# A change to a kernel

A Trainium2 kernel in raw Bass. Each change is traced through the code before it is run; then its result is given, and at the end why.

## The kernel

This version passes the check below. Parts that the changes do not touch are left out, as marked.

~~~python
from contextlib import ExitStack
import concourse.bass as bass
from concourse import mybir
F32 = mybir.dt.float32
F32R = mybir.dt.float32r
I32 = mybir.dt.int32
ALU = mybir.AluOpType
ACT = mybir.ActivationFunctionType
P = 128
D = 128
QUAD = 32
J = P // QUAD
BANK = 512
BLOCK = 2
WIDE = BLOCK * P
E_RING = 8
X_SLOTS = 2
HOT_RING = 3
# ... lines 19 to 27 stand in the diff
    out = []
    for i, x in enumerate(positions):
        if out and x == out[-1][1] + out[-1][2]:
            out[-1][2] += 1
        else:
            out.append([i, x, 1])
    return out
def dlrm_kernel(nc, dense, ids, id_columns, tables, w1, b1, w2, b2, w3, out):
    B = dense.shape[0]
    TILES = B // P
    F = len(tables)
    V = F + 1
    C = V - 1
    PAIRS = V * C // 2
    N1, N2 = w2.shape
    M1, M2 = N1 // P, N2 // P
    CH = 3
    PC = PAIRS // CH
    assert PC * CH == PAIRS and PC <= P and sum(GROUPS) == TILES and B == P * TILES
    NH = len(HOT)
    BLOCKS = TILES // BLOCK
    assert len(HOT_TABLES) == BLOCKS and max(HOT_TABLES) == NH
    chunks = [tables[f].shape[0] // KR for f in HOT]
    assert all(tables[f].shape[0] == KR * n for f, n in zip(HOT, chunks))
    chunk_at = [sum(chunks[:i]) for i in range(NH + 1)]
    kinds = sorted(set(chunks))
    row_at = {n: sum(kinds[:k]) for k, n in enumerate(kinds)}
    slot_of = [sorted(HOT).index(f) for f in HOT]
    units = [(n, range(i, min(i + 2, HOT_TABLES[n]))) for n in range(BLOCKS) for i in range(0, HOT_TABLES[n], 2)]
    UNITS = len(units)
    units_to = [sum(m < n for m, _ in units) for n in range(BLOCKS + 1)]
    hot_groups, steps = [], []
    for u, (n, pair) in enumerate(units):
        for half, i in enumerate(pair):
            for c in range(0, chunks[i], HOT_WIDE):
                w = min(HOT_WIDE, chunks[i] - c)
                steps += [(len(hot_groups), k) for k in range(w)]
                hot_groups.append((u, half, i, c, w))
    STEPS, HOTS = len(steps), len(hot_groups)
    hots_to = [sum(x[0] < u for x in hot_groups) for u in range(UNITS + 1)]
    steps_to = [sum(chunks[i] for _, pair in units[:u] for i in pair) for u in range(UNITS + 1)]
    low_pieces = [(i, x, min(x + BANK, chunks[i] * D)) for i in range(NH) for x in range(0, chunks[i] * D, BANK)]
    lows_to = [sum(i < n for i, _, _ in low_pieces) for n in range(NH + 1)]
    first_use = {}
    for a, (u, half, i, c, w) in enumerate(hot_groups):
        first_use.setdefault(i, a)
    members = []
    for t in range(TILES):
# ... lines 76 to 81 stand in the diff
        ring_rows[k % E_RING] += len(m) - (0 in m)
        gathers_by.append(ring_rows[k % E_RING])
    XW = P * V
    first_pair = [g * C - g * (g - 1) // 2 for g in range(V)]
# ... lines 86 to 154 stand in the diff
            return ctx.enter_context(nc.sbuf_tensor(name, shape, dt))
        def sem(name):
            return ctx.enter_context(nc.semaphore(name))
        ident = sb("ident", [P, P])
        ids_sb = sb("ids_sb", [P, TILES * F], I32)
        row_of_i = sb("row_of_i", [P, sum(kinds)], I32)
        rows_in = sb("rows_in", [P, E_RING, GATHER_GROUP, D])
        vecs = sb("vecs", [P, X_SLOTS, XW])
        tab_hi = sb("tab_hi", [P, chunk_at[NH], D], F32R)
        tab_lo = sb("tab_lo", [P, chunk_at[NH], D], F32R)
        id_rows = sb("id_rows", [P, ID_RING, 2 * WIDE], I32)
        hots = sb("hots", [P, HOT_RING, HOT_WIDE, WIDE], F32R)
        picked = sb("picked", [P, 2, NH, WIDE])
        gram = sb("gram", [P, C * BLOCK * QUAD])
        pairs_row = sb("pairs_row", [P, J, PAIRS])
        pairs_col = sb("pairs_col", [P, CH, BLOCK, J, QUAD])
        dense_col = sb("dense_col", [P, 3, BLOCK, P])
        w1_dense = sb("w1_dense", [P, N1])
        w1_pairs = sb("w1_pairs", [P, CH, N1])
        w2_sb = sb("w2_sb", [P, M1, N2])
        w3_sb = sb("w3_sb", [P, M2])
        b1_sb = sb("b1_sb", [P, M1])
        b2_sb = sb("b2_sb", [P, M2])
        hidden = sb("hidden", [P, M1 + M2, WIDE])
        y_sb = sb("y_sb", [P, TILES])
        h1, h2 = hidden[:, 0:M1, :], hidden[:, M1:M1 + M2, :]
        flat = {"hidden": hidden[:, :, :].rearrange("p m n -> p (m n)"), "gram": gram[:, :],
                "w2": w2_sb[:, :, :].rearrange("p m n -> p (m n)"), "vecs1": vecs[:, 1, :],
                "pairs_row": pairs_row[:, :, :].rearrange("p j n -> p (j n)"),
                "w1_pairs": w1_pairs[:, :, :].rearrange("p c n -> p (c n)")}
        rooms = [("hidden", 0), ("gram", 0), ("w2", 0), ("vecs1", 0), ("vecs1", 1), ("vecs1", 2), ("pairs_row", 0),
                 ("w1_pairs", 0), ("hidden", 0), ("pairs_row", 0)][:NH]
        room_of = [name for name, _ in rooms]
        last_in = {name: max(i for i in range(NH) if room_of[i] == name) for name in room_of}
        stage = [flat[name][0:KR, n * chunks[i] * D:(n + 1) * chunks[i] * D] for i, (name, n) in enumerate(rooms)]
        w1_second = flat["hidden"][:, M1 * WIDE:M1 * WIDE + N1]
        assert M2 * WIDE == N1
        turn_ps = ctx.enter_context(nc.psum_tensor("turn_ps", [P, BANK], F32))
        gram_ps = [ctx.enter_context(nc.psum_tensor(f"gram_ps{i}", [P, BANK], F32)) for i in range(2)]
        mlp_ps = [ctx.enter_context(nc.psum_tensor(f"mlp_ps{i}", [P, BANK], F32)) for i in range(2)]
        pick_ps = [ctx.enter_context(nc.psum_tensor(f"pick_ps{i}", [P, BANK], F32)) for i in range(2)]
        row_of = ctx.enter_context(nc.psum_tensor("row_of", [P, sum(kinds)], F32))
        ids_landed = sem("ids_landed")
        landed = [sem(f"landed{s}") for s in range(E_RING)]
        dense_landed = [sem(f"dense_landed{s}") for s in range(2)]
        table_landed = [sem(f"table_landed{i}") for i in range(NH)]
        id_rows_landed = [sem(f"id_rows_landed{s}") for s in range(ID_RING)]
        weights_landed = sem("weights_landed")
# ... lines 203 to 205 left out
        gram_zero = sem("gram_zero")
# ... lines 207 to 209 left out
        table_lo = sem("table_lo")
        turned = sem("turned")
        turn_taken = sem("turn_taken")
        picks_placed = sem("picks_placed")
        hot_made = sem("hot_made")
        hot_used = sem("hot_used")
        pick_taken = sem("pick_taken")
        gram_done = sem("gram_done")
# ... lines 218 to 220 left out
        y_stored = sem("y_stored")
        WEIGHT_LOADS = 2 + CH + 4
        block = ctx.enter_context(nc.Block())
        def wait_taken(eng, number):
            eng.wait_ge(bank_taken[number % 2], number // 2 + 1)
        def slot_vecs(t):
            return vecs[:, t % X_SLOTS, :].rearrange("p (s v) -> p s v", v=V)
        def gram_of(g):
            return gram[:, 0:C * GROUPS[g] * QUAD].rearrange("p (f k q) -> p f k q", f=C, q=QUAD)
        def unit_ids(u):
            n, pair = units[u]
            lo, hi = sorted((HOT[pair[0]], HOT[pair[-1]]))
            return id_columns[lo:hi + 1:max(1, hi - lo), n * WIDE:(n + 1) * WIDE]
# ... lines 234 to 242 stand in the diff
            eng.dma_start(stage[i][KR_A:KR, :], rows[KR_A:KR, :]).then_inc(table_landed[i], 16)
        @block.sync
        def _(sp):
            sp.dma_start(ids_sb[:, :], ids.rearrange("(p t) f -> p (t f)", t=TILES)).then_inc(ids_landed, 16)
            def load_dense(t):
                k = group_at[t]
                if k >= E_RING:
                    sp.wait_ge(turned, k - E_RING + 1)
                sp.dma_start(rows_in[:, k % E_RING, 0, :],
                             dense.rearrange("(p t) d -> t p d", t=TILES)[t]).then_inc(dense_landed[t % 2], 16)
            def load_ids(u):
                if u >= ID_RING:
                    sp.wait_ge(hot_made, hots_to[u - ID_RING + 1])
                m = len(units[u][1])
# ... lines 257 to 262 stand in the diff
            load_ids(1)
            load_table(sp, 3)
            load_ids(2)
            load_table(sp, 5)
            load_table(sp, 6)
# ... lines 268 to 274 stand in the diff
            load_ids(4)
            sp.dma_start(w1_dense[:, :], w1[0:D, :]).then_inc(weights_landed, 16)
            sp.dma_start(w3_sb[:, :], w3.rearrange("(k p) n -> p (k n)", p=P),
                         allow_slow_non_contiguous=True).then_inc(weights_landed, 16)
            sp.dma_start(b1_sb[:, :], b1.rearrange("(k p) -> p k", p=P),
                         allow_slow_non_contiguous=True).then_inc(weights_landed, 16)
            sp.dma_start(b2_sb[:, :], b2.rearrange("(k p) -> p k", p=P),
                         allow_slow_non_contiguous=True).then_inc(weights_landed, 16)
            sp.wait_ge(table_lo, lows_to[last_in["w2"] + 1])
            sp.dma_start(w2_sb[:, :, :], w2.rearrange("(k p) n -> p k n", p=P)).then_inc(weights_landed, 16)
# ... lines 285 to 300 stand in the diff
        @block.gpsimd
        def _(pool):
            nc.gpsimd.memset(ident[:, :], 0.0).then_inc(row_of_made, 1)
            pool.wait_ge(row_of_made, 1)
            nc.gpsimd.affine_select(out=ident[:, :], in_=ident[:, :], compare_op=ALU.not_equal, fill=1.0, base=0,
                                    pattern=[[-1, P]], channel_multiplier=1).then_inc(ident_ready, 1)
            for n in kinds:
                nc.gpsimd.iota(row_of_i[:, row_at[n]:row_at[n] + n], [[1, n]], base=0,
                               channel_multiplier=n).then_inc(row_of_made, 1)
            pool.wait_ge(ids_landed, 16)
            for t in range(TILES):
                for g, group in enumerate(members[t]):
                    k = group_at[t] + g
                    if k >= E_RING:
                        pool.wait_ge(turned, k - E_RING + 1)
                    for i, pos in enumerate(group):
# ... lines 317 to 319 left out
                        nc.gpsimd.indirect_dma_start(
                            rows_in[:, k % E_RING, i, :], None, tables[f],
                            bass.IndirectOffsetOnAxis(ap=ids_sb[:, t * F + f:t * F + f + 1], axis=0),
                        ).then_inc(landed[k % E_RING], 16)
        @block.tensor
        def _(pe):
            def take_bank(number):
                if number >= 2:
                    wait_taken(pe, number - 2)
                return number % 2
            def turn(t, g):
                k = group_at[t] + g
                pe.wait_ge(landed[k % E_RING], 16 * gathers_by[k])
                if g == 0:
                    pe.wait_ge(dense_landed[t % 2], 16 * (t // 2 + 1))
                if k >= 1:
                    pe.wait_ge(turn_taken, k)
                for i in range(len(members[t][g])):
# ... lines 338 to 370 stand in the diff
                                              flat[:, s * V + 1:(s + 1) * V], flat[:, s * V:s * V + C],
                                              start=True, stop=True)
                if q == QUAD // 2 - 1:
                    mm.then_inc(gram_done, 1)
            def rows(g, fill):
                w = GROUPS[g] * QUAD
                per = P // w
                if fill[0] == 0:
                    pe.wait_ge(gram_taken, 2 * (g_last[g] + 1))
                if g == 0 and fill[0] == 0:
                    pe.wait_ge(table_lo, lows_to[NH])
                b = take_bank(use_at["rows", g, fill])
                for i, f in enumerate(fill[::per]):
                    n = min(per, fill[-1] + 1 - f)
                    mm = nc.tensor.transpose(mlp_ps[b][0:n * w, i * P:(i + 1) * P],
                                             gram[:, f * w:(f + n) * w], ident[:, :])
                mm.then_inc(bank_full[b], 1)
            def pairs(g, c):
                w = GROUPS[g] * QUAD
                if c == 0:
                    wait_taken(pe, use_at["rows", g, FILLS[-1]])
                    wait_taken(pe, use_at["rows", g, FILLS[-2]])
                b = take_bank(use_at["pairs", g, c])
                for j in range(J):
                    mm = nc.tensor.transpose(mlp_ps[b][0:PC, j * w:(j + 1) * w],
                                             pairs_row[0:w, j, c * PC:(c + 1) * PC], ident[0:w, 0:w])
                mm.then_inc(bank_full[b], 1)
            def layer1(g, m):
                n = GROUPS[g] * P
                if g == 0 and m == 0:
                    pe.wait_ge(w1_added, 1)
                    pe.wait_ge(weights_landed, 16 * WEIGHT_LOADS)
                if m == 0:
                    pe.wait_ge(turn_taken, group_at[g_last[g]] + 1)
                    wait_taken(pe, use_at["pairs", g, CH - 1])
                    wait_taken(pe, use_at["pairs", g, CH - 2])
                b = take_bank(use_at["layer1", g, m])
                nc.tensor.matmul(mlp_ps[b][:, 0:n], w1_dense[:, m * P:(m + 1) * P],
                                 dense_col[:, g % 3, 0:GROUPS[g], :].rearrange("p k s -> p (k s)"),
                                 start=True, stop=False)
                for c in range(CH):
                    mm = nc.tensor.matmul(
                        mlp_ps[b][:, 0:n], w1_pairs[0:PC, c, m * P:(m + 1) * P],
                        pairs_col[0:PC, c, 0:GROUPS[g], :, :].rearrange("p k j q -> p (k j q)"),
                        start=False, stop=(c == CH - 1))
                mm.then_inc(bank_full[b], 1)
            def layer2(g, m):
                n = GROUPS[g] * P
                b = take_bank(use_at["layer2", g, m])
                for k in range(M1):
                    wait_taken(pe, use_at["layer1", g, k])
                    mm = nc.tensor.matmul(mlp_ps[b][:, 0:n], w2_sb[:, k, m * P:(m + 1) * P], h1[:, k, 0:n],
                                          start=(k == 0), stop=(k == M1 - 1))
                mm.then_inc(bank_full[b], 1)
            def layer3(g, _):
                b = take_bank(use_at["layer3", g, 0])
                for m in range(M2):
                    wait_taken(pe, use_at["layer2", g, m])
                for k in range(GROUPS[g]):
                    for m in range(M2):
# ... lines 431 to 451 stand in the diff
            number = use_at["rows", g, fill]
            b = number % 2
            eng.wait_ge(bank_full[b], number // 2 + 1)
            for k, f in enumerate(fill):
                i, n = divmod(k, per)
                src = mlp_ps[b][n * w:(n + 1) * w, i * P:(i + 1) * P].rearrange("p (j v) -> p j v", j=J)
                op = copy(pairs_row[0:w, :, first_pair[f]:first_pair[f] + C - f], src[:, :, f:C])
            op.then_inc(bank_taken[b], 1)
        @block.vector
        def _(dve):
            def bank_ready(number):
                dve.wait_ge(bank_full[number % 2], number // 2 + 1)
                return number % 2
            def low_half(i, _):
                dve.wait_ge(table_landed[i], 32)
                low = tab_lo[0:KR, chunk_at[i]:chunk_at[i + 1], :].rearrange("p c d -> p (c d)")
                for n in range(lows_to[i], lows_to[i + 1]):
                    _, x, y = low_pieces[n]
                    dve.wait_ge(hi_shown, n + 1)
                    nc.vector.tensor_tensor(low[:, x:y], stage[i][:, x:y], mlp_ps[n % 2][0:KR, 0:y - x],
                                            ALU.subtract).then_inc(table_lo, 1)
            def hot(a):
                u, half, i, c, w = hot_groups[a]
                if a == hots_to[u]:
                    dve.wait_ge(id_rows_landed[u % ID_RING], 16 * (u // ID_RING + 1))
                if a >= HOT_RING:
                    dve.wait_ge(hot_used, a - HOT_RING + 1)
                at = id_half(u, half) * WIDE
                row = row_at[chunks[i]] + c
                nc.vector.tensor_tensor(
                    hots[0:KR, a % HOT_RING, 0:w, :],
                    id_rows[0:KR, u % ID_RING, at:at + WIDE].unsqueeze(1).to_broadcast([KR, w, WIDE]),
                    row_of[0:KR, row:row + w].unsqueeze(2).to_broadcast([KR, w, WIDE]),
                    ALU.is_equal).then_inc(hot_made, 1)
            def take_products(t, h):
                g = group_of[t]
                k = t - g_first[g]
                dve.wait_ge(gram_done, 2 * t + h + 1)
                nc.vector.tensor_copy(
                    gram_of(g)[:, :, k, QUAD // 2 * h:QUAD // 2 * (h + 1)],
                    gram_ps[h][:, 0:QUAD // 2 * C].rearrange("p (q f) -> p f q", f=C),
                ).then_inc(gram_taken, 1)
            def rows(g, fill):
                if rows_on_dve(fill):
                    take_rows(dve, nc.vector.tensor_copy, g, fill)
            def pairs(g, c):
                w = GROUPS[g]
                b = bank_ready(use_at["pairs", g, c])
                nc.vector.tensor_copy(
# ... lines 501 to 514 stand in the diff
                        share[name](x, y)
            dve.wait_ge(row_of_made, 1 + len(kinds))
            nc.vector.tensor_copy(row_of[:, :], row_of_i[:, :]).then_inc(row_of_ready, 1)
            for h in range(2):
                nc.vector.memset(gram_ps[h][:, :], 0.0).then_inc(gram_zero, 1)
            dve.wait_ge(row_of_ready, 1)
            low_half(0, 0)
# ... lines 522 to 535 stand in the diff
                act.wait_ge(table_landed[i], 32)
                high = tab_hi[0:KR, chunk_at[i]:chunk_at[i + 1], :].rearrange("p c d -> p (c d)")
                nc.scalar.copy(high, stage[i]).then_inc(table_hi, 1)
                act.wait_ge(table_hi, i + 1)
                for n in range(lows_to[i], lows_to[i + 1]):
                    _, x, y = low_pieces[n]
                    if n >= 2:
                        act.wait_ge(table_lo, n - 1)
                    nc.scalar.copy(mlp_ps[n % 2][0:KR, 0:y - x], high[:, x:y]).then_inc(hi_shown, 1)
            def take_pick(u):
                n, pair = units[u]
                act.wait_ge(hot_used, hots_to[u + 1])
                if n >= 2:
                    act.wait_ge(picks_placed, BLOCK * (n - 1))
                a, b = slot_of[pair[0]], slot_of[pair[-1]]
                assert b >= a
# ... lines 552 to 569 stand in the diff
                for i, pos, n in runs(members[t][g]):
                    op = nc.scalar.copy(slot[:, :, pos:pos + n],
                                        turn_ps[:, i * P:(i + n) * P].rearrange("p (v s) -> p s v", v=n))
# ... lines 573 to 580 stand in the diff
                    at = slot_of[HOT.index(features[i])]
                    op = nc.scalar.copy(slot_vecs(t)[:, :, pos:pos + m],
                                        picked[:, n % 2, at:at + m, k * P:(k + 1) * P].rearrange("p v s -> p s v"))
                if which[-1] == units_to[n + 1] - units_to[n] - 1:
                    op.then_inc(picks_placed, 1)
            def rows(g, fill):
                if not rows_on_dve(fill):
                    if g == 0:
                        act.wait_ge(table_lo, lows_to[last_in["pairs_row"] + 1])
                    take_rows(act, nc.scalar.copy, g, fill)
            def bank_ready(number):
                act.wait_ge(bank_full[number % 2], number // 2 + 1)
                return number % 2
            def layer1(g, m):
                n = GROUPS[g] * P
                if g == 0 and m == 0:
                    act.wait_ge(table_lo, lows_to[last_in["hidden"] + 1])
                    act.wait_ge(weights_landed, 16 * WEIGHT_LOADS)
                    act.wait_ge(w1_added, 1)
                b = bank_ready(use_at["layer1", g, m])
                nc.scalar.activation(h1[:, m, 0:n], mlp_ps[b][:, 0:n], ACT.Relu,
                                     bias=b1_sb[:, m:m + 1]).then_inc(bank_taken[b], 1)
            def layer2(g, m):
                n = GROUPS[g] * P
                b = bank_ready(use_at["layer2", g, m])
                nc.scalar.activation(h2[:, m, 0:n], mlp_ps[b][:, 0:n], ACT.Relu,
                                     bias=b2_sb[:, m:m + 1]).then_inc(bank_taken[b], 1)
            def layer3(g, _):
                b = bank_ready(use_at["layer3", g, 0])
# ... lines 610 to 616 stand in the diff
                        share[name](x, y)
            for i in ACT_LOADS:
# ... lines 619 to 639 stand in the diff
    from concourse.bass_utils import run_bass_kernel_spmd
    nc = bacc.Bacc("TRN2", target_bir_lowering=False, num_devices=1)
    arrays = {}
    def dram_in(name, a):
        a = np.ascontiguousarray(a)
        arrays[name] = a
        return nc.dram_tensor(name, a.shape, mybir.dt.from_np(a.dtype), kind="ExternalInput").ap()
    ids = np.asarray(inputs["ids"])
    B, F = ids.shape
    tiles = B // P
    dense = dram_in("dense", inputs["r_dense_features"])
    ids_ap = dram_in("ids", ids)
# ... lines 652 to 658 left out
~~~

## The check

Each version is built for the chip and then run in the instruction-level simulator with its race detector on. The run must end, and the outputs must be finite and agree with the reference within bounds. A version can fail by a data race, a semaphore race, a deadlock, NaN or inf, wrong values, a read of memory that it has not written, or a refusal by the build. The simulator fills memory that was never written with NaN and refuses most reads of bytes that still belong to an earlier tile.

## Change 1, to the kernel above

~~~diff
--- before.py
+++ after.py
@@ -19,9 +19,13 @@
 HOT_WIDE = 4
 ID_RING = 3
 GATHER_GROUP = 4
+HOT_STEP = 0.295
+LATE = 0.4
+REST, AHEAD = 195.0, 10.0
+TABLE_AT = (6.0, 3.1)
 ACT_LOADS = [0, 2, 4]
 HOT = [0, 7, 8, 10, 15, 22, 23, 24, 6]
-HOT_TABLES = [8, 8, 8, 9, 8, 9, 8, 9]
+HOT_TABLES = [8, 8, 9, 8, 9, 8, 9, 9]
 GROUPS = [2, 2, 2, 2, 2, 2, 2, 1, 1]
 KR, KR_A = 125, 112
 def runs(positions):
@@ -76,6 +80,7 @@
         arrive = [0] + [f + 1 for f in range(F) if f not in HOT[:HOT_TABLES[t // BLOCK]]]
         members.append([arrive[g:g + GATHER_GROUP] for g in range(0, len(arrive), GATHER_GROUP)])
     group_at = [sum(len(m) for m in members[:t]) for t in range(TILES)]
+    group_of_turn = [(t, g) for t in range(TILES) for g in range(len(members[t]))]
     ring_rows = [0] * E_RING
     gathers_by = []
     for k, m in enumerate(m for tile in members for m in tile):
@@ -86,69 +91,186 @@
     g_first = [sum(GROUPS[:g]) for g in range(len(GROUPS))]
     g_last = [g_first[g] + GROUPS[g] - 1 for g in range(len(GROUPS))]
     group_of = [g for g, w in enumerate(GROUPS) for _ in range(w)]
-    BURSTS = 4
-    AHEAD = 1
-    def steps_after(t, i):
-        n, k = divmod(t * BURSTS + i + 1 + AHEAD, BLOCK * BURSTS)
-        here, then = steps_to[units_to[min(n + 1, BLOCKS)]], steps_to[units_to[min(n + 2, BLOCKS)]]
-        return here + (then - here) * k // (BLOCK * BURSTS)
-    def mixed(picks, others):
-        out = []
-        for n, piece in enumerate(others):
-            out += [piece] + picks[-(-len(picks) * n // len(others)):-(-len(picks) * (n + 1) // len(others))]
-        return out if others else list(picks)
-    TURN_AFTER = [0, 1, 1, 2, 3, 3]
+    QUARTERS = 4
     ROWS_FILL = 8
     FILLS = [range(r, min(r + ROWS_FILL, C)) for r in range(0, C, ROWS_FILL)]
-    rows_of = lambda g: [("rows", g, r) for r in FILLS]
     rows_on_dve = lambda fill: (FILLS.index(fill) - len(FILLS)) % 2 == 1
-    pairs_of = lambda g: [("pairs", g, c) for c in range(CH)]
-    layer1_of = lambda g: [("layer1", g, m) for m in range(M1)]
-    layer2_of = lambda g: [("layer2", g, m) for m in range(M2)]
-    layer3_of = lambda g: [("layer3", g, 0)]
-    after = {(t, i): [] for t in range(TILES) for i in range(BURSTS)}
-    before = {t: [] for t in range(TILES + 1)}
-    late = {part: [] for part in ("layer1", "layer2", "layer3")}
-    for i in range(HOT_TABLES[1], NH):
-        after[0, 1 + 2 * (i - HOT_TABLES[1])] += [("table", i, 0)]
-    after[2, 0] += [("w1_add", 0, 0)]
-    for g, e in enumerate(g_last[:-1]):
-        after[e + 1, 0] += rows_of(g)[:2]
-        after[e + 1, 1] += rows_of(g)[2:]
-        after[e + 1, 2] += pairs_of(g)[:1]
-        after[e + 1, 3] += pairs_of(g)[1:]
-        layers = layer1_of(g) + layer2_of(g) + layer3_of(g)
-        start, end = BURSTS * (e + 2), BURSTS * (g_last[g + 1] + 1) + 2
-        for n, part in enumerate(layers):
-            t, i = divmod(start + (end - start) * n // len(layers), BURSTS)
-            if t < TILES:
-                after[t, i].append(part)
+    row_pieces = [[("rows", g, r) for r in FILLS] + [("pairs", g, c) for c in range(CH)] for g in range(len(GROUPS))]
+    layer_pieces = [[("layer1", g, m) for m in range(M1)] + [("layer2", g, m) for m in range(M2)] + [("layer3", g, 0)]
+                    for g in range(len(GROUPS))]
+    def planned():
+        order, put = [], {}
+        pe, act, dve, pool = 8.0, 8.0, 3.0, 3.5
+        bank_free, banks = [0.0, 0.0], 0
+        rest = 0.0
+        turn_free, gram_free, pick_free = 0.0, [0.0, 0.0], [0.0, 0.0]
+        landed, turned, hot_at, done = [], [], {}, {}
+        turns = [(t, g) for t in range(TILES) for g in range(len(members[t]))]
+        prods = [(t, i) for t in range(TILES) for i in range(QUARTERS)]
+        rows, layers = [x for g in row_pieces for x in g], [x for g in layer_pieces for x in g]
+        picks = list(range(HOTS))
+        to_place = [(t, x) for t in range(TILES)
+                    for x in ([range(0, units_to[t // BLOCK + 1] - units_to[t // BLOCK])] if t % BLOCK else
+                              [range(0, units_to[t // BLOCK + 1] - units_to[t // BLOCK] - 1),
+                               range(units_to[t // BLOCK + 1] - units_to[t // BLOCK] - 1,
+                                     units_to[t // BLOCK + 1] - units_to[t // BLOCK])])]
+        if True:
+            to_place = [(0, range(x, x + 1)) for x in range(units_to[1])] + [x for x in to_place if x[0] > 0]
+        def append(piece, at):
+            order.append(piece)
+            put[piece] = at
+        def shown(i):
+            return TABLE_AT[0] + TABLE_AT[1] * i
+        def low(i, dve, act):
+            for _ in range(lows_to[i + 1] - lows_to[i]):
+                dve = max(dve, act) + 0.65
+            return dve
+        def high(i, act):
+            return max(act, shown(i)) + 1.04 + 0.3 * (lows_to[i + 1] - lows_to[i])
+        lo_at = {}
+        for i in range(2):
+            act = high(i, act)
+            if i == 0:
+                dve = low(0, dve, act)
+                for a in range(HOT_RING):
+                    dve += hot_groups[a][4] * HOT_STEP + 0.05
+                    hot_at[a] = dve
             else:
-                late[part[0]].append(part)
-    g = len(GROUPS) - 1
-    before[TILES] = (mixed(late["layer1"], rows_of(g)) + mixed(late["layer2"], pairs_of(g))
-                     + mixed(late["layer3"], layer1_of(g)) + layer2_of(g) + layer3_of(g))
-    def between(t, i):
-        picks = [("pick", t, s) for s in range(steps_after(t, i - 1), steps_after(t, i))]
-        turns = [("turn", t + 1, g) for g in range(len(members[t + 1])) if TURN_AFTER[g] == i
-                 ] if t + 1 < TILES else []
-        return mixed(picks, mixed(after[t, i], turns))
-    def at_first():
-        out = []
-        n = steps_after(0, -1)
-        table_after = {chunk_at[i] - 3 * HOT_WIDE: i for i in range(2, HOT_TABLES[1])}
-        assert max(table_after) < n
-        for s in range(n):
-            out.append(("pick", 0, s))
-            out += [("table", table_after[s], 0)] if s in table_after else []
-            out += [("turn", 0, g) for g in range(len(members[0]))
-                    if s + 1 == n * (4 * len(members[0]) + 6 * (g + 1)) // (10 * len(members[0]))]
-        return out
+                dve = low(1, dve, act)
+            lo_at[i] = dve
+        w1_waits = True
+        while prods or layers or picks or rows:
+            k = len(landed)
+            while k < len(turns) and (k < E_RING or k - E_RING < len(turned)):
+                t, g = turns[k]
+                pool = max(pool, turned[k - E_RING] if k >= E_RING else 0.0) + 1.247 * len([x for x in members[t][g] if x])
+                landed.append(pool + 2.2)
+                k += 1
+            while to_place:
+                t, x = to_place[0]
+                u = units_to[t // BLOCK] + x[-1]
+                if ("took", u) not in done or t >= X_SLOTS and ("products", t - X_SLOTS, QUARTERS - 1) not in put:
+                    break
+                append(("place", t, x), act)
+                act = max(act, done["took", u], done[("products", t - X_SLOTS)] if t >= X_SLOTS else 0.0) + 0.25 + 0.3 * len(x)
+                done["placed", t] = act
+                to_place.pop(0)
+            ready = []
+            if len(turned) < len(landed):
+                t, g = turns[len(turned)]
+                old = group_of[t] - 3
+                if (t < X_SLOTS or ("products", t - X_SLOTS, QUARTERS - 1) in put) and \
+                        (g or old < 0 or ("layer1", old, M1 - 1) in put):
+                    ready.append((max(landed[len(turned)] + LATE, turn_free), 0, ("turn", t, g)))
+            if prods:
+                t, i = prods[0]
+                last = group_at[t] + len(members[t]) - 1
+                g = group_of[t]
+                if len(turned) > last and not any(x[0] == t for x in to_place) and \
+                        (i != 1 or t != g_first[g] or g == 0 or row_pieces[g - 1][len(FILLS) - 1] in put):
+                    ready.append((max(done["turn", last], done["placed", t], gram_free[i // 2] if i % 2 == 0 else 0.0), 1,
+                                  ("products", t, i)))
+            if rows:
+                piece = rows[0]
+                g, n = piece[1], row_pieces[piece[1]].index(piece)
+                free = bank_free[banks % 2]
+                if ("table", NH - 1, 0) in put and ("products", g_last[g], QUARTERS - 1) in put and (
+                        n != len(FILLS) or g == 0 or ("layer1", g - 1, M1 - 1) in put):
+                    if n == 0:
+                        free = max(free, done["taken", g_last[g]])
+                    if n == len(FILLS):
+                        free = max(free, done["rows", g])
+                    ready.append((free, 2, piece))
+            if layers:
+                piece = layers[0]
+                g = piece[1]
+                free = bank_free[banks % 2]
+                if row_pieces[g][-1] in put:
+                    need = {"layer1": ("pairs", g), "layer2": ("layer1", g), "layer3": ("layer2", g)}[piece[0]]
+                    ready.append((max(free, done[need]), 3, piece))
+            if picks:
+                a = picks[0]
+                u, half, i, c, w = hot_groups[a]
+                n = units[u][0]
+                ends = a + 1 == hots_to[u + 1]
+                if (not ends or n < 2 or all(x[0] >= BLOCK * (n - 1) for x in to_place)) and i in lo_at:
+                    at = max(hot_at[a], lo_at[i] if first_use[i] == a else 0.0)
+                    if a == hots_to[u]:
+                        at = max(at, pick_free[u % 2])
+                    n, part = divmod(BLOCKS * (rest + AHEAD) / REST, 1)
+                    n = min(int(n), BLOCKS)
+                    here, then = (hots_to[units_to[min(x, BLOCKS)]] for x in (n + 1, n + 2))
+                    due = a < here + (then - here) * part
+                    was_pick = bool(order) and [x for x in order if x[0] not in ("place", "table")][-1:] and \
+                        [x for x in order if x[0] not in ("place", "table")][-1][0] == "pick"
+                    ready.append((at, 4 if was_pick or not due else -1, ("pick", 0, a)))
+            assert ready, (order[-20:], to_place[:3])
+            now = [x for x in ready if x[0] <= pe + 0.05]
+            at, _, piece = min(now, key=lambda x: x[1]) if now else min(ready, key=lambda x: x[0])
+            name, x, y = piece
+            pe = max(pe, at)
+            append(piece, pe)
+            began = pe
+            if name == "turn":
+                turns_n = len(members[x][y])
+                pe += 0.107 * turns_n + 0.05
+                turned.append(pe)
+                act = max(act, pe) + (0.27 if y == 0 else 0.0) + 0.2 + 0.13 * turns_n + 0.15 * (len(runs(members[x][y])) - 1)
+                turn_free = done["turn", group_at[x] + y] = act
+            elif name == "products":
+                pe += 0.78
+                prods.pop(0)
+                if y % 2:
+                    dve = gram_free[y // 2] = max(dve, pe) + 0.6
+                    done["taken", x] = dve
+                done["products", x] = pe
+            elif name == "pick":
+                u, half, i, c, w = hot_groups[y]
+                pe += 0.242 * w
+                picks.pop(0)
+                if y + HOT_RING < HOTS:
+                    dve = max(dve, pe) + hot_groups[y + HOT_RING][4] * HOT_STEP + 0.05
+                    hot_at[y + HOT_RING] = dve
+                if y + 1 == hots_to[u + 1]:
+                    act = max(act, pe) + 0.6
+                    done["took", u] = pick_free[u % 2] = act
+                for i in range(2, NH):
+                    if first_use[i] == y + HOT_RING:
+                        append(("table", i, 0), act)
+                        act = high(i, act)
+                        dve = low(i, dve, act)
+                        lo_at[i] = dve
+            else:
+                b = banks % 2
+                banks += 1
+                wide = GROUPS[x] / 2
+                if name == "rows":
+                    pe += 0.6 if wide == 1 else 0.35
+                    rows.pop(0)
+                    if rows_on_dve(y):
+                        dve = bank_free[b] = max(dve, pe) + 0.205 * len(y)
+                    else:
+                        act = bank_free[b] = max(act, pe) + 0.21 * len(y)
+                    done["rows", x] = max(done.get(("rows", x), 0.0), bank_free[b])
+                elif name == "pairs":
+                    pe += 0.5
+                    rows.pop(0)
+                    dve = bank_free[b] = done["pairs", x] = max(dve, pe) + 0.45
+                else:
+                    pe += {"layer1": 1.75, "layer2": 1.75, "layer3": 0.9}[name] * (wide if wide == 1 else 0.56)
+                    layers.pop(0)
+                    act = bank_free[b] = done[name, x] = max(act, pe) + 0.47
+            if name != "pick":
+                rest += pe - began
+        return order, put, pe, pool, rest
+    order, put, _, _, _ = planned()
     use_at = {}
-    for t in range(TILES + 1):
-        for piece in before[t] + [x for i in range(BURSTS) for x in after.get((t, i), [])]:
-            if piece[0] not in ("table", "w1_add"):
-                use_at[piece] = len(use_at)
+    for piece in order:
+        if piece[0] in ("rows", "pairs", "layer1", "layer2", "layer3"):
+            use_at[piece] = len(use_at)
+    at_order = {piece: n for n, piece in enumerate(order)}
+    w1_add_at = at_order["layer1", 0, 0]
+    order.insert(w1_add_at, ("w1_add", 0, 0))
     ctx = ExitStack()
     with ctx:
         def sb(name, shape, dt=F32):
@@ -234,9 +356,6 @@
         def id_half(u, half):
             pair = units[u][1]
             return 1 - half if HOT[pair[0]] > HOT[pair[-1]] else half
-        def units_shown(t):
-            s = min(STEPS, steps_after(t, BURSTS - 1)) - 1
-            return min(UNITS, hot_groups[min(HOTS - 1, steps[s][0] + HOT_RING)][0] + 1)
         def load_table(eng, i):
             rows = tables[HOT[i]].rearrange("(p c) d -> p (c d)", c=chunks[i])
             eng.dma_start(stage[i][0:KR_A, :], rows[0:KR_A, :]).then_inc(table_landed[i], 16)
@@ -257,6 +376,9 @@
                 sp.dma_start(id_rows[:, u % ID_RING, 0:m * WIDE].rearrange("p (m n) -> p m n", m=m),
                              unit_ids(u).unsqueeze(0).to_broadcast([P, m, WIDE])
                              ).then_inc(id_rows_landed[u % ID_RING], 16)
+            def load_w1_second(_):
+                sp.wait_ge(table_lo, lows_to[last_in["hidden"] + 1])
+                sp.dma_start(w1_second, w1[D + PAIRS:2 * D + PAIRS, :]).then_inc(weights_landed, 16)
             load_ids(0)
             load_table(sp, 1)
             load_dense(0)
@@ -268,7 +390,7 @@
             load_dense(1)
             load_table(sp, 7)
             load_ids(3)
-            for i in range(HOT_TABLES[1], NH):
+            for i in range(HOT_TABLES[0], NH):
                 if room_of[i] in room_of[:i]:
                     sp.wait_ge(table_lo, lows_to[1 + max(k for k in range(i) if room_of[k] == room_of[i])])
                 load_table(sp, i)
@@ -285,16 +407,11 @@
             sp.wait_ge(table_lo, lows_to[last_in["w1_pairs"] + 1])
             for c in range(CH):
                 sp.dma_start(w1_pairs[0:PC, c, :], w1[D + c * PC:D + (c + 1) * PC, :]).then_inc(weights_landed, 16)
-            u = 5
-            for t in range(TILES):
-                while u < units_shown(t):
-                    load_ids(u)
-                    u += 1
-                if t == 1:
-                    sp.wait_ge(table_lo, lows_to[last_in["hidden"] + 1])
-                    sp.dma_start(w1_second, w1[D + PAIRS:2 * D + PAIRS, :]).then_inc(weights_landed, 16)
-                if t + 2 < TILES:
-                    load_dense(t + 2)
+            later = [(at_order["pick", 0, max(0, hots_to[u - ID_RING + 1] - 1 - HOT_RING)], load_ids, u) for u in range(5, UNITS)]
+            later += [(at_order[("turn",) + group_of_turn[max(0, group_at[t] - E_RING)]], load_dense, t) for t in range(2, TILES)]
+            later += [(at_order["table", NH - 1, 0], load_w1_second, 0)]
+            for _, load, x in sorted(later, key=lambda x: x[0]):
+                load(x)
             wait_taken(sp, use_at["layer3", len(GROUPS) - 1, 0])
             sp.dma_start(out.rearrange("(p t) n -> p (t n)", t=TILES), y_sb[:, :]).then_inc(y_stored, 16)
             sp.wait_ge(y_stored, 16)
@@ -338,33 +455,33 @@
                     mm = nc.tensor.transpose(turn_ps[:, i * P:(i + 1) * P],
                                              rows_in[:, k % E_RING, i, :], ident[:, :])
                 mm.then_inc(turned, 1)
-            def pick(s):
-                a, k = steps[s]
+            def pick(_, a):
                 u, half, i, c0, w = hot_groups[a]
-                c = c0 + k
-                if first_use[i] == a and k == 0:
+                if first_use[i] == a:
                     pe.wait_ge(table_lo, lows_to[i + 1])
                     pe.wait_ge(table_hi, i + 1)
-                if half == 0 and c == 0 and u >= 2:
+                if a == hots_to[u] and u >= 2:
                     pe.wait_ge(pick_taken, u - 1)
-                if k == 0:
-                    pe.wait_ge(hot_made, a + 1)
+                pe.wait_ge(hot_made, a + 1)
                 out = pick_ps[u % 2][:, half * WIDE:(half + 1) * WIDE]
-                nc.tensor.matmul(out, tab_hi[0:KR, chunk_at[i] + c, :], hots[0:KR, a % HOT_RING, k, :],
-                                 start=(c == 0), stop=False)
-                mm = nc.tensor.matmul(out, tab_lo[0:KR, chunk_at[i] + c, :], hots[0:KR, a % HOT_RING, k, :],
-                                      start=False, stop=(c == chunks[i] - 1))
-                if k == w - 1:
-                    mm.then_inc(hot_used, 1)
+                for k in range(w):
+                    c = c0 + k
+                    nc.tensor.matmul(out, tab_hi[0:KR, chunk_at[i] + c, :], hots[0:KR, a % HOT_RING, k, :],
+                                     start=(c == 0), stop=False)
+                    mm = nc.tensor.matmul(out, tab_lo[0:KR, chunk_at[i] + c, :], hots[0:KR, a % HOT_RING, k, :],
+                                          start=False, stop=(c == chunks[i] - 1))
+                mm.then_inc(hot_used, 1)
             def products(t, i):
                 flat = vecs[:, t % X_SLOTS, :]
-                h, q0 = divmod(i * QUAD // BURSTS, QUAD // 2)
+                h, q0 = divmod(i * QUAD // QUARTERS, QUAD // 2)
+                if t == 0 and i == 0:
+                    pe.wait_ge(gram_zero, 2)
                 if i == 0:
                     pe.wait_ge(turn_taken, group_at[t] + len(members[t]))
                     pe.wait_ge(picks_placed, t + 1)
                 if t >= 1 and q0 == 0:
                     pe.wait_ge(gram_taken, 2 * (t - 1) + h + 1)
-                for q in range(q0, q0 + QUAD // BURSTS):
+                for q in range(q0, q0 + QUAD // QUARTERS):
                     for j in range(J):
                         s = QUAD * j + QUAD // 2 * h + q
                         mm = nc.tensor.matmul(gram_ps[h][QUAD * j:QUAD * j + C, q * C:(q + 1) * C],
@@ -431,21 +548,14 @@
                         mm = nc.tensor.matmul(mlp_ps[b][:, k:k + 1], h2[:, m, k * P:(k + 1) * P], w3_sb[:, m:m + 1],
                                               start=(m == 0), stop=(m == M2 - 1))
                 mm.then_inc(bank_full[b], 1)
-            share = {"pick": lambda t, s: pick(s), "turn": turn, "rows": rows, "pairs": pairs, "layer1": layer1,
+            share = {"pick": pick, "turn": turn, "products": products, "rows": rows, "pairs": pairs, "layer1": layer1,
                      "layer2": layer2, "layer3": layer3}
             def do_share(pieces):
                 for name, x, y in pieces:
                     if name in share:
                         share[name](x, y)
             pe.wait_ge(ident_ready, 1)
-            do_share(at_first())
-            pe.wait_ge(gram_zero, 2)
-            for t in range(TILES):
-                do_share(before[t])
-                for i in range(BURSTS):
-                    products(t, i)
-                    do_share(between(t, i))
-            do_share(before[TILES])
+            do_share(order)
         def take_rows(eng, copy, g, fill):
             w = GROUPS[g] * QUAD
             per = P // w
@@ -501,14 +611,16 @@
                     pairs_col[0:PC, c, 0:w, :, :].rearrange("p k j q -> p j k q"),
                     mlp_ps[b][0:PC, 0:J * w * QUAD].rearrange("p (j k q) -> p j k q", j=J, q=QUAD),
                 ).then_inc(bank_taken[b], 1)
-            def pick(t, s):
-                a, k = steps[s]
-                if k == hot_groups[a][4] - 1 and a + HOT_RING < HOTS:
+            def pick(_, a):
+                if a + HOT_RING < HOTS:
                     hot(a + HOT_RING)
+            def products(t, i):
+                if i % 2:
+                    take_products(t, i // 2)
             def w1_add(_, __):
                 dve.wait_ge(weights_landed, 16 * WEIGHT_LOADS)
                 nc.vector.tensor_tensor(w1_dense[:, :], w1_dense[:, :], w1_second, ALU.add).then_inc(w1_added, 1)
-            share = {"pick": pick, "rows": rows, "pairs": pairs, "table": low_half, "w1_add": w1_add}
+            share = {"pick": pick, "products": products, "rows": rows, "pairs": pairs, "table": low_half, "w1_add": w1_add}
             def do_share(pieces):
                 for name, x, y in pieces:
                     if name in share:
@@ -522,14 +634,7 @@
             for a in range(HOT_RING):
                 hot(a)
             low_half(1, 0)
-            do_share(at_first())
-            for t in range(TILES):
-                do_share(before[t])
-                for i in range(BURSTS):
-                    do_share(between(t, i))
-                    if (i + 1) % (BURSTS // 2) == 0:
-                        take_products(t, i // (BURSTS // 2))
-            do_share(before[TILES])
+            do_share(order)
         @block.scalar
         def _(act):
             def high_half(i, _):
@@ -552,18 +657,18 @@
                 nc.scalar.copy(picked[:, n % 2, a:b + 1:max(1, b - a), :],
                                pick_ps[u % 2][:, 0:len(pair) * WIDE].rearrange("p (m n) -> p m n", n=WIDE)
                                ).then_inc(pick_taken, 1)
-            def pick(t, s):
-                u = hot_groups[steps[s][0]][0]
-                if s + 1 == steps_to[u + 1]:
+            def pick(_, a):
+                u = hot_groups[a][0]
+                if a + 1 == hots_to[u + 1]:
                     take_pick(u)
-                    if units[u][0] == 0 and u >= 1:
-                        place_picked(0, range(u - 1, u))
+            def slot_free(t):
+                if t == 1:
+                    act.wait_ge(table_lo, lows_to[last_in["vecs1"] + 1])
+                if t >= X_SLOTS:
+                    act.wait_ge(gram_done, 2 * (t - X_SLOTS + 1))
             def take_turned(t, g):
                 g_of, slot = group_of[t], slot_vecs(t)
-                if t >= X_SLOTS and g == 0:
-                    act.wait_ge(gram_done, 2 * (t - X_SLOTS + 1))
-                if t == 1 and g == 0:
-                    act.wait_ge(table_lo, lows_to[last_in["vecs1"] + 1])
+                slot_free(t)
                 act.wait_ge(turned, group_at[t] + g + 1)
                 if g == 0:
                     nc.scalar.copy(dense_col[:, g_of % 3, t - g_first[g_of], :], turn_ps[:, 0:P])
@@ -573,8 +678,7 @@
                 op.then_inc(turn_taken, 1)
             def place_picked(t, which):
                 n, k = divmod(t, BLOCK)
-                if not which:
-                    return
+                slot_free(t)
                 act.wait_ge(pick_taken, units_to[n] + which[-1] + 1)
                 features = sorted(HOT[i] for u in which for i in units[units_to[n] + u][1])
                 for i, pos, m in runs([f + 1 for f in features]):
@@ -610,7 +714,7 @@
                 nc.scalar.copy(y_sb[:, g_first[g]:g_first[g] + GROUPS[g]],
                                mlp_ps[b][:, 0:GROUPS[g]]).then_inc(bank_taken[b], 1)
             share = {"pick": pick, "turn": take_turned, "layer1": layer1, "layer2": layer2, "layer3": layer3,
-                     "rows": rows, "table": high_half}
+                     "rows": rows, "table": high_half, "place": place_picked}
             def do_share(pieces):
                 for name, x, y in pieces:
                     if name in share:
@@ -619,21 +723,7 @@
                 load_table(nc.scalar, i)
             high_half(0, 0)
             high_half(1, 0)
-            do_share(at_first())
-            place_picked(0, range(units_to[1] - 1, units_to[1]))
-            for t in range(TILES):
-                do_share(before[t])
-                placed = 0
-                for i in range(BURSTS):
-                    do_share(between(t, i))
-                    if 1 <= i < BURSTS - 1 and t + 1 < TILES:
-                        n, k = divmod(t + 1, BLOCK)
-                        done = units_to[n + 1] - units_to[n]
-                        if not k:
-                            done = sum(steps_to[u + 1] <= steps_after(t, i) for u in range(units_to[n], units_to[n + 1]))
-                        place_picked(t + 1, range(placed, done))
-                        placed = done
-            do_share(before[TILES])
+            do_share(order)
 def kernel(**inputs):
     import numpy as np
     import concourse.bacc as bacc
~~~

### Trace

1. Hunks in order.
 - Constants: planner timings are added. HOT_TABLES becomes [8,8,9,8,9,8,9,9], so table 8 is first used in block 2.
 - `group_of_turn` is added.
 - The static burst schedule gives way to `planned()`, which yields one `order`; `use_at`, `at_order` and the `w1_add` insertion come from it.
 - `units_shown` goes and `load_w1_second` comes (hidden, weights_landed).
 - The SP loop range uses HOT_TABLES[0]; later SP loads are sorted by `at_order`.
 - PE: pick works per hot group, the gram_zero wait moves into products(0,0), `do_share(order)`.
 - DVE: pick and products come from `order`.
 - ACT: `slot_free` is shared by turns and places, `place` comes from `order`, pick no longer places.

2. Sizes. B = 16 tiles, since GROUPS sums to 16. Units per block are 4,4,5,4,5,4,5,5, so UNITS = 36. The planner's 1.04 us high-half copy matches 1024 columns at 0.186 + 0.833 ns each, so chunks are about 8, or two hot groups of w = 4 per table. The tile shapes support this: with `M2 * WIDE == N1` and N1 = 512, the w2 room holds 1024 columns. Tensor allocations are unchanged.

3. All three compute engines walk the same `order`. If every wait refers to an event earlier in `order`, no cycle forms. The remaining steps test each wait against the planner's `put` gates.

4. Tables. Table i>=2 is appended when `first_use[i] == y + HOT_RING`. With two groups per table, first_use[2] = 4, so table 2 follows pick 1, table 5 follows pick 7, table 7 follows pick 11 and table 8 follows its own first_use minus 3. On DVE, hot(y+3) comes first, then low_half. The PE reads the table at pick first_use[i], later in `order`. Table 8's DMA precedes load_ids(4) on SP and needs only table_lo for table 0.

5. Can `slot_free(1)` deadlock? ACT at turn(1,0) waits `table_lo` for table 5, whose high half ACT runs at ("table",5,0). No `put` gate enforces that order, so the planner's clock decides. Gathers of tile 0 are 3+4+4+4+3 rows and tile 1's first group has 3: pool ends at 3.5 + 21*1.247 = 29.69, landed is 31.89, and with LATE 32.29. Picks: low(0) ends near 10.94, hots 0–2 at 12.17, 13.40 and 14.63, low(1) at 15.93; then each table costs 2*1.23 + 1.3 = 3.76 us of DVE. hot 7 is ready near 24.7, so pick 7 and table 5 come near 25, well before 32.29. ACT therefore meets table 5 first. For place(1), unit 3 must be taken, hence all of picks 0–15 and table 5.

6. SP's fixed part. load_ids(4) waits hot_made 8, met by hot 7 at pick 4. w2 needs table 2, w1_pairs needs table 7 (pick 11). SP then reaches load_ids(5), used by hot 20 at pick 17, and load_dense(2), used at turn(2,0). That turn needs products(0,3), which needs the whole of block 0 placed. Both uses lie after pick 11.

7. SP's sorted part. load_ids(u) waits `hots_to[u-2]`; that hot is made at pick hots_to[u-2]-4, exactly its key. load_dense(t) waits turned group_at[t]-7, whose turn index group_at[t]-8 is its key. w1_second waits all table_lo, key table 8. Each consumer lies after its key, and SP is blocked only by events with smaller keys, so nothing is circular. Semaphore sharing: dense t+2 issues after turn index about group_at[t]+2 finishes, past the wait of turn(t,0); id load u+3 issues after the unit-u hots.

8. Weights. The loads are w1_dense, w3, b1, b2, w2, three w1_pairs and w1_second: 9 = 2+3+4. rows need ("table",8,0) in put, layer1 needs rows and pairs, so w1_add is after table 8 and after SP's last weight key. The hidden room is released by table_lo, which follows hi_shown and so ACT's stage read too. layer2 writes h2 only after ACT's w1_added wait.

9. mlp_ps. Tables and tower share its banks. The planner puts rows(0) after table 8, and PE waits `table_lo, lows_to[NH]` there. Thereafter take_bank waits number-2. Interleaved layers can separate the last two fills, so are earlier fills still covered by `FILLS[-1]` and `FILLS[-2]`? When fill N is issued, take_bank has covered N-2 and N-3; only N-1 and N remain, and both waits cover them when they are fills. The same holds for pairs.

10. Buffer reuse. gram: products(g_first,1) requires rows(g-1) finished in order; DVE writes after gram_done, and the Trainium skill's TensorE page states that MATMULs start and complete in program order. pairs_col: pairs(g,0) requires layer1(g-1,3) put, and DVE waits bank_full afterwards. pairs_row: rows(g+1) follow pairs(g) on PE. dense_col, ring 3: turn(t,0) requires layer1 of group minus 3. h1 and h2: layers run serially.

11. vecs and picked. A turn or place for t>=2 requires products(t-2,3) put, and slot_free waits gram_done 2(t-1), the right value. take_pick in block n waits picks_placed 2(n-1); the planner requires all tiles below that placed. picks_placed rises once per tile, on the last unit's range, and to_place runs in tile order. Products(t,0) waits t+1 plus turn_taken for all groups.

12. Could the planner stall at block 2? products(2,1) needs rows(0), which need table 8, which needs block 2's picks. Those unit ends need only tiles 0 and 1 placed, and these wait for no products. It advances; the `assert ready` is not met.

13. PE pick. `start=(c == 0)` per half; half 0 is complete before half 1's start clears the bank's bits, so nothing partial is lost. hot_used rises on the last matmul of the group. pick_ps reuse waits pick_taken u-1. gram_zero is awaited before the first gram matmul.

14. Feature 6 in block 2: members drops it, unit 12 is the single pair, and features 6,7,8 are contiguous in sorted HOT, so the run copy picks the right slices.

15. Weighing: the riskiest new access is ACT's slot-1 write at turn(1,0). `act.wait_ge(table_lo, lows_to[last_in["vecs1"] + 1])` orders the data, and the plan's 25 against 32 us keeps that wait from being circular. No fault survived; the forecast is a pass, with residual risk in the unseen lines.

Verdict before the run: it passes the check (chance of passing: 86 in 100).

### Result

The version passed the check. It also gave the right result on a Trainium2 chip.

## Why change 1 passed

A near version deadlocked:

~~~text
DeadlockException: Deadlock detected!
simulate(): machine quiescent with 39 timeline(s) still parked — deadlock:
  core 0 I-1724: parked on SemWait { wait: SyncWait { sync_type: semaphore, id: 131, ant_name: Some("table_lo"), wait_mode: sem_ge_imm, wait_value: Some(20), wait_reg: None }, receive_overhead_ns: 29 }
  core 0 I-417: parked on SemWait { wait: SyncWait { sync_type: semaphore, id: 132, ant_name: Some("turned"), wait_mode: sem_ge_imm, wait_value: Some(13), wait_reg: None }, receive_overhead_ns: 8 }
[cut]
~~~

From that version to this one (the hunks that bear on the fault; 4 others are left out):

~~~diff
--- before.py
+++ after.py
@@ -22,8 +22,9 @@
 HOT_STEP = 0.295
 LATE = 0.4
+REST, AHEAD = 195.0, 10.0
 TABLE_AT = (6.0, 3.1)
 ACT_LOADS = [0, 2, 4]
 HOT = [0, 7, 8, 10, 15, 22, 23, 24, 6]
-HOT_TABLES = [8, 9, 9, 9, 9, 9, 9, 9]
+HOT_TABLES = [8, 8, 9, 8, 9, 8, 9, 9]
 GROUPS = [2, 2, 2, 2, 2, 2, 2, 1, 1]
 KR, KR_A = 125, 112
@@ -173,5 +175,5 @@
                 g, n = piece[1], row_pieces[piece[1]].index(piece)
                 free = bank_free[banks % 2]
-                if ("products", g_last[g], QUARTERS - 1) in put and (
+                if ("table", NH - 1, 0) in put and ("products", g_last[g], QUARTERS - 1) in put and (
                         n != len(FILLS) or g == 0 or ("layer1", g - 1, M1 - 1) in put):
                     if n == 0:
@@ -261,5 +270,5 @@
             use_at[piece] = len(use_at)
     at_order = {piece: n for n, piece in enumerate(order)}
-    w1_add_at = at_order["rows", 0, FILLS[0]]
+    w1_add_at = at_order["layer1", 0, 0]
     order.insert(w1_add_at, ("w1_add", 0, 0))
     ctx = ExitStack()
@@ -382,5 +391,5 @@
             load_table(sp, 7)
             load_ids(3)
-            for i in range(HOT_TABLES[1], NH):
+            for i in range(HOT_TABLES[0], NH):
                 if room_of[i] in room_of[:i]:
                     sp.wait_ge(table_lo, lows_to[1 + max(k for k in range(i) if room_of[k] == room_of[i])])
~~~

Table 8 is where the start-up could most easily have broken. `ACT_LOADS` brings in tables 0, 2 and 4, and the printed SP calls name 3, 5, 6 and 7 after `load_table(sp, 1)`. Only `for i in range(HOT_TABLES[0], NH)` covers table 8, as `range(8, 9)`.

In the near version `HOT_TABLES` is `[8, 9, ...]` and the bound is `HOT_TABLES[1]`, so the loop is `range(9, 9)` and no printed line loads table 8. DVE can then never get past `dve.wait_ge(table_landed[i], 32)` for table 8, `table_lo` stops short of `lows_to[NH]`, and PE makes no more turns. The message fits: one instruction waits for `table_lo` 20 and another for `turned` 13. That 20 is `lows_to[NH]`, waited on by PE or SP, is likely only; the message does not name the engine. The rule comes from the code: each table index needs a load on some queue.

Here either bound gives 8, since `HOT_TABLES[1]` is 8 again.

A second hazard was closed too. `w1_second` needs table 8's `table_lo`, so a `w1_add` ahead of table 8 on DVE would wait on itself. `("table", NH - 1, 0) in put` and `at_order["layer1", 0, 0]` prevent that. Whether the near order reached it is not shown.

The trace in hindsight. The forecast was right. Step 4 decided it, with "Table 8's DMA precedes load_ids(4) on SP"; it did not ask which loop bound makes that DMA exist. Step 8 gave the second protection, that rows and layer1 come after table 8.

Step 2 is false in "two hot groups of w = 4 per table": nine tables of 8 chunks give 18 low pieces, while the near version waits for `table_lo` 20, so at least one table exceeds 8 chunks and has three groups or more.

The pick numbers and times in steps 4 to 6 rest on that guess, since the table shapes are left out. The pass settles step 5's doubt about `slot_free(1)` for this plan.

To carry over. When a table of counts is changed, recompute every loop bound indexed from it and check that each item waited on is still loaded exactly once. In a planned order, also check that a step waiting on a late load stands after the piece that frees that load's buffer.
